# A change to a kernel

A Trainium2 kernel in raw Bass. Each change is traced through the code before it is run; then its result is given, and at the end why.

## The inputs

The reference program's inputs, by name, type and shape:

~~~text
x: float32 [8, 128, 128]
ctx_1024: float32 [8, 77, 128]
mask_1x1xSxS2_bk1: bool [1, 1, 128, 77]
L0_attn_ln_gamma: float32 [128]
L0_attn_ln_beta: float32 [128]
L0_attn_w_qkv: float32 [128, 384]
L0_attn_b_qkv: float32 [384]
L0_attn_w_out: float32 [128, 128]
L0_attn_b_out: float32 [128]
L0_xattn_Wq: float32 [128, 128]
L0_xattn_Wkv: float32 [128, 256]
L0_xattn_Wp: float32 [128, 128]
L0_xattn_bp: float32 [128]
L0_xattn_ln_g: float32 [8]
L0_xattn_ln_b: float32 [8]
L0_ffn_gate_w: float32 [8, 128]
L0_ffn_down_w: float32 [8, 64, 128]
L0_ffn_down_b: float32 [8, 64]
L0_ffn_up_w: float32 [8, 128, 64]
L0_ffn_up_b: float32 [8, 128]
L1_attn_ln_w: float32 [128]
L1_attn_ln_b: float32 [128]
L1_attn_r_w1: float32 [128, 64]
L1_attn_r_b1: float32 [64]
L1_attn_r_w2: float32 [64, 1]
L1_attn_r_b2: float32 [1]
L1_attn_Wq: float32 [128, 128]
L1_attn_bq: float32 [128]
L1_attn_Wk: float32 [128, 128]
L1_attn_bk: float32 [128]
L1_attn_Wv: float32 [128, 128]
L1_attn_bv: float32 [128]
L1_attn_Wo: float32 [128, 128]
L1_attn_bo: float32 [128]
L1_attn_in_w: float32 [128, 512]
L1_attn_conv_w: float32 [256, 4]
L1_attn_conv_b: float32 [256]
L1_attn_xproj_w: float32 [256, 40]
L1_attn_dt_w: float32 [8, 256]
L1_attn_dt_b: float32 [256]
L1_attn_A_log: float32 [256, 16]
L1_attn_Dp: float32 [256]
L1_attn_out_w: float32 [256, 128]
L1_xattn_W_q: float32 [128, 128]
L1_xattn_W_k: float32 [128, 128]
L1_xattn_W_v: float32 [128, 128]
L1_xattn_W_o: float32 [128, 128]
L1_ffn_gate_w: float32 [128, 8]
L1_ffn_Wg: float32 [8, 128, 256]
L1_ffn_Wu: float32 [8, 128, 256]
L1_ffn_Wd: float32 [8, 256, 128]
~~~

## The kernel

This version passes the check below. Parts that the changes do not touch are left out, as marked.

~~~python
from contextlib import ExitStack
import math
import numpy as np
import concourse.bass as bass
from concourse import mybir
F32 = mybir.dt.float32
BF16 = mybir.dt.bfloat16
U8 = mybir.dt.uint8
ALU = mybir.AluOpType
ACT = mybir.ActivationFunctionType
AX = mybir.AxisListType
B, T, D = 8, 128, 128
H, HD = 16, 8
G = 4
J = H // G
NU = B * G
NC = 77
VW = 32
HB = B // 2
E0, BN = 8, 64
KSEL = T // 4
TS = T - KSEL
DC, DS, DTR = 4, 16, 8
DIN = 2 * D
NH = DIN // 128
E1, IW = 8, 256
NI = IW // 128
EPS = 1e-5
MASKED = -1e30
K_PARTS = [(0, 32), (32, 64), (64, 96)] + [(n, n + 8) for n in range(96, B * H, 8)]
class Ring:
    def __init__(self, banks, full, copied, jobs):
        self.banks, self.full, self.copied, self.jobs = banks, full, copied, jobs
        self.index = {name: n for n, name in enumerate(jobs)}
        self.filled = self.emptied = 0
    def fill(self, pe, name):
        n, size = self.filled, len(self.banks)
        assert self.jobs[n] == name, (self.jobs[n], name)
        if n >= size:
            pe.wait_ge(self.copied, n - size + 1)
        self.filled += 1
        return self.banks[n % size]
    def take(self, reader, name):
        n = self.emptied
        assert self.jobs[n] == name, (self.jobs[n], name)
        reader.wait_ge(self.full, n + 1)
        self.emptied += 1
        return self.banks[n % len(self.banks)]
    def wait_copied(self, eng, *names):
        eng.wait_ge(self.copied, max(self.index[n] for n in names) + 1)
    def drain(self, pe):
        if self.filled:
            pe.wait_ge(self.copied, self.filled)
class Count:
    def __init__(self, sem):
        self.sem, self.n = sem, 0
    def then(self, ins):
        ins.then_inc(self.sem, 1)
        self.n += 1
        return self.n
# ... lines 61 to 85 left out
        self.xb_ready = sem(f"{name}_xb_ready")
ACT_JOBS = (["ctxT.0", "ctxT.1", "x0T.0", "x0T.1", "q1.0", "k1.0", "q1.1", "k1.1"]
            + ["x1T.0", "down3T", "up3T", "gate3T", "x1T.1", "k2.0", "k2.1", "q2T.0", "q2T.1"]
            + ["x2T.0"] + [f"hid.{t}.{c}" for c in range(2) for t in range(4)]
            + ["xnT.0", "xnT.1", "router.0", "router.1", "srow.0", "srow.1", "W5T", "xprojT", "Wdt.0", "Wdt.1", "k5.0", "k5.1", "v5.0", "v5.1", "xpT.0", "xpT.1"]
            + ["qa", "ka", "permT.0", "permT.1"] + [f"conv.{h}.{c}" for h in range(2) for c in range(2)]
            + [f"z.{h}.{c}" for h in range(2) for c in range(2)] + [f"delta.{h}.{c}" for h in range(2) for c in range(2)]
            + ["x4T.0", "x4T.1", "q5.0", "q5.1", "x5T.0"])
DVE_JOBS = (["v1.0", "v1.1", "kv.0", "kv.1", "kv.2", "kv.3", "q2.0", "q2.1"]
            + ["x2T.1", "logits8", "cT", "cexp", "up.0", "up.1", "scol"]
            + ["cumU", "va", "BC.0", "BC.1", "oaT", "dposA.0", "dposA.1", "dposS.0", "dposS.1", "dl.0", "dl.1", "x5T.1", "logits6"])
def build(nc, a, out):
    ctx = ExitStack()
    with ctx:
        _build(nc, ctx, a, out)
def _build(nc, ctx, a, out):
    def sb(name, shape, dt=F32):
        return ctx.enter_context(nc.sbuf_tensor(name, shape, dt))
    def sem(name):
        return ctx.enter_context(nc.semaphore(name))
    PS = ctx.enter_context(nc.psum_tensor("PS", [128, 8, 512], F32))
    ident = sb("ident", [128, 128])
    identb = sb("identb", [128, 128], BF16)
    before = sb("before", [128, 128])
    after = sb("after", [128, 128])
# ... lines 111 to 113 left out
    headmask = sb("headmask", [128, J])
# ... lines 115 to 117 left out
    earlier = sb("earlier", [8, 8, 8])
# ... lines 119 to 144 left out
    inw4 = sb("inw4", [128, 2 * DIN]); convw = sb("convw", [128, DIN, DC]); convb = sb("convb", [128, NH])
# ... lines 146 to 152 left out
    X = [sb(f"X{i}", [128, B, D]) for i in range(2)]
    XH = sb("XH", [128, B, D])
    XB = sb("XB", [128, B, D])
# ... lines 156 to 171 left out
    R = sb("R", [128, B, D]); st = sb("st", [128, B, 6]); mv = sb("mv", [128, B, 2]); ve = sb("ve", [128, B]); rstd = sb("rstd", [128, B])
# ... lines 173 to 177 left out
    aring = Ring([0, 1, 2, 3], sem("act_bank_full"), sem("act_bank_copied"), ACT_JOBS)
    dring = Ring([4, 5, 6, 7], sem("dve_bank_full"), sem("dve_bank_copied"), DVE_JOBS)
# ... lines 180 to 182 left out
    def event(name):
        if name not in ev:
            ev[name] = sem(name)
        return ev[name]
# ... lines 187 to 189 left out
    def bank4(i, p=128):
        return PS[0:p, i, :].rearrange("p (b t) -> p b t", b=4)
    x_src = a["x"].rearrange("b t d -> t b d")
    def col(ap):
        return ap.rearrange("(p o) -> p o", o=1)
    def row(ap, p=128):
        return ap.rearrange("(o n) -> o n", o=1).to_broadcast([p, ap.shape[0]])
# ... lines 197 to 233 left out
    def loaded(eng, *keys):
        for k in keys:
            eng.wait_ge(ld[k], need[k])
    def load(eng, *keys):
        for k in keys:
            for dst, src in loads[k]:
                eng.dma_start(dst, src, allow_slow_non_contiguous=True).then_inc(ld[k], 16)
    W768 = B * TS
    du = untransposed[:].rearrange("p (h n) -> p h n", h=NH)
    xc = V2full[:, 0:NH * W768].rearrange("p (h n) -> p h n", h=NH)
    zs = V2full[:, NH * W768:2 * NH * W768].rearrange("p (h n) -> p h n", h=NH)
    delta = big[:, 0:2 * W768].rearrange("p (h n) -> p h n", h=NH)
    def spare(t):
        return t[:].rearrange("p b d -> p (b d)")[:, 0:W768]
# ... lines 248 to 251 left out
    NDA, NDB, NHS, NHC = len(dA), len(dBu), len(hst), len(hC)
    kM2flat = kM2[:].rearrange("p j b n -> p (j b n)")
    Bsb = [kM2flat[:, i * W768:(i + 1) * W768] for i in range(2)]
    Csb = [kM2flat[:, 2 * W768:3 * W768], spare(XH)]
# ... lines 256 to 259 left out
    PADT = DC - 1 + T
    xpT = sb("xpT", [128, B, PADT])
# ... lines 262 to 265 left out
    pos = sb("pos", [128, B]); posa = sb("posa", [128, B])
    Perm = gt; PermT = eq
    qTa = ctxT[:].rearrange("p b t -> p (b t)")[:, 0:B * KSEL].rearrange("p (b k) -> p b k", b=B); kMa = PT[:].rearrange("p a j t -> p (a j t)")[:, 0:J * B * KSEL].rearrange("p (j b k) -> p j b k", j=J, b=B); va = R[:, 0:2, :]
    Pa = convw[:].rearrange("p n c -> p (n c)").rearrange("p (n k) -> p n k", k=KSEL)
    PaT = XB[:].rearrange("p b d -> p (b d)").rearrange("p (n k) -> p n k", k=KSEL)
    mxa = sb("mxa", [128, 2 * H]); sma = sb("sma", [128, 2 * H])
    oa, oaT = R[:, 2:4, :], R[:, 4:6, :]
    qGa = qG[:].rearrange("p i g t -> p (i g t)").rearrange("p (g b k) -> p g b k", g=G, b=B)
    Ebflat = Eb[0:96].rearrange("p a j t -> p (a j t)")
    sqb = sq[0:96].rearrange("p b d -> p (b d)").bitcast(BF16)
    BC, BC3 = Ebflat[:, 0:W768], Ebflat[:, W768:].bitcast(BF16)[:, 0:W768]
    BCh, BCm = sqb[:, 0:W768], sqb[:, W768:2 * W768]
    dpos = qc
# ... lines 279 to 290 left out
    def _(sp):
        load(sp, "x0", "a1")
        sp.wait_ge(event("upb_zero"), 1)
        load(sp, "l2", "l3", "l4", "l5", "ssm", "bc4", "g6")
        sp.wait_ge(dring.full, dring.index["dl.1"] + 1)
        sp.dma_start(Wg6, a["L1_ffn_Wg"].rearrange("e d n -> d e n")).then_inc(experts_loaded, 16)
        sp.dma_start(Wu6, a["L1_ffn_Wu"].rearrange("e d n -> d e n")).then_inc(experts_loaded, 16)
# ... lines 298 to 304 left out
    def _(pool):
        P_ = nc.gpsimd
        def step(ins):
            pool.wait_ge(pool_step.sem, pool_step.then(ins))
        def affine(t, op, pattern, multiplier=1):
            return P_.affine_select(out=t, in_=t, compare_op=op, fill=1.0, base=0, pattern=pattern,
                                    channel_multiplier=multiplier)
# ... lines 312 to 315 left out
        step(P_.memset(eps_col[:], EPS))
        affine(ident[:], ALU.not_equal, [[-1, 128]]).then_inc(const_ready, 1)
        pool.wait_ge(const_ready, 1)
        P_.memset(identb[:], 0.0)
# ... lines 320 to 336 left out
        def value_ones(*values):
            for v in values:
                ins = P_.memset(v[:, :, :, HD:VW], 0.0)
            step(ins)
            for v in values:
                ins = P_.memset(v[:, :, :, HD:HD + 1], 1.0)
            ins.then_inc(event("v_ones"), 1)
        powers = Count(ln_rstd)
        def rstds():
            for c in range(2):
                pool.wait_ge(ln_var, powers.n + 1)
                h = slice(c * HB, (c + 1) * HB)
                powers.then(P_.tensor_tensor(out=rstd[:, h], in0=ve[:, h], in1=neg_half[:], op=ALU.pow))
        def attention_pool(at, query_jobs, meanwhile={}, later=None):
            def queries(b):
                aring.wait_copied(pool, query_jobs[b // HB])
                if b >= 2:
                    pool.wait_ge(at.scores_ready, G * (b - 1))
                P_.tensor_tensor(out=qG[:, b % 2], in0=qT[:, b, :].rearrange("p (o t) -> p o t", o=1).to_broadcast([128, G, T]),
                                 in1=groupmask[:].rearrange("p (g o) -> p g o", o=1).to_broadcast([128, G, T]), op=ALU.mult)\
                    .then_inc(at.queries_ready, 1)
# ... lines 358 to 370 left out
        def wide(bias):
            return bias[:].rearrange("p (o n) -> p o n", o=1).to_broadcast([128, B, D])
# ... lines 373 to 375 left out
        def key_squares():
            dring.wait_copied(pool, "kv.3")
            P_.tensor_tensor(out=sq[0:NC], in0=qc[0:NC], in1=qc[0:NC], op=ALU.mult).then_inc(event("k_sq"), 1)
        k_parts = iter(K_PARTS)
        def key_rstds():
            if (part := next(k_parts, None)) is None:
                return
            n = slice(*part)
            pool.wait_ge(event("k_ss"), 2)
            P_.tensor_tensor(out=hr1[0:NC, n], in0=hvar[0:NC, n], in1=half_bh[0:NC, 0:n.stop - n.start], op=ALU.pow)\
                .then_inc(event("k_rstd"), 1)
        def residual1():
            loaded(pool, "x0", "x1", "a1")
            step(P_.tensor_tensor(out=XB[:], in0=X[0][:], in1=X[0][:], op=ALU.add))
            P_.tensor_tensor(out=XB[:], in0=XB[:], in1=wide(bo1), op=ALU.add).then_inc(at1.xb_ready, 1)
        def residual2():
            loaded(pool, "l2")
            P_.tensor_tensor(out=XB[:], in0=X[1][:], in1=wide(bp2), op=ALU.add).then_inc(at2.xb_ready, 1)
# ... lines 394 to 437 left out
    def _(act):
        A_ = nc.scalar.activation
        def step(ins):
            act.wait_ge(act_step.sem, act_step.then(ins))
        def copy_out(name, dst, view, func=ACT.Identity, **kw):
            A_(dst, view(aring.take(act, name)), func, **kw).then_inc(aring.copied, 1)
        def masked(name, dst, view, scale, shift):
            i = aring.take(act, name)
            for j in range(J):
                ins = A_(dst(j), view(i), ACT.Identity, scale=scale[:, j:j + 1],
                         **({"bias": shift[:, j:j + 1]} if shift is not None else {}))
            ins.then_inc(aring.copied, 1)
        def bank_full(i):
            return PS[:, i, :]
        def bank_ctx(i):
            return PS[:, i, 0:HB * NC].rearrange("p (b n) -> p b n", b=HB)
        def half(t, c):
            return t[:, c * HB:(c + 1) * HB, :]
        def attention_scalar(at, between):
            nk = at.nk
            for s in range(-1, NU + 16):
# ... lines 459 to 468 left out
                if s >= 6 and (s - 6) % G == 0 and (s - 6) // G < B:
                    b = (s - 6) // G
                    act.wait_ge(at.pv_done, G * b + G)
                    if b:
                        act.wait_ge(at.out_ready, b)
                    A_(outT[:], bank4(5 + b % 2), ACT.Copy).then_inc(at.outT_copied, 1)
                if s >= 12 and (s - 12) % G == 0 and (s - 12) // G < B:
                    b = (s - 12) // G
                    act.wait_ge(at.normedT_ready, b + 1)
                    if b >= 2:
                        act.wait_ge(at.proj_ready, b - 1)
                    A_(oNT[:, b % 2, :], PS[:, 7, 0:128], ACT.Copy).then_inc(at.normedT_copied, 1)
                if s in between:
                    between[s]()
        tables = iter(range(8))
        def table(func):
            k = next(tables)
            A_(table_out[:, k:k + 1], eps_col[:], func)
# ... lines 487 to 497 left out
        def x1_half():
            copy_out("x1T.0", half(xT, 0), bank4)
            copy_out("down3T", down3T[:], bank_full)
        def mixture_weights():
            copy_out("up3T", up3T[:], bank4)
            copy_out("gate3T", gate3T[:], lambda i: PS[:, i, 0:E0])
# ... lines 504 to 506 left out
        def key2_copies(c):
            masked(f"k2.{c}", lambda j: kM2[:, j, c * HB:(c + 1) * HB, :], bank_ctx, sc2, sh2)
        key2_copies(0)
        table(ACT.Sqrt)
        act.wait_ge(event("q_ss"), 1)
        A_(hr0[:], hss[:], ACT.Sqrt, scale=1.0 / HD, bias=eps_col[:]).then_inc(event("q_std"), 1)
        table(ACT.Exp)
        key2_copies(1)
# ... lines 515 to 517 left out
        dring.wait_copied(act, "logits8")
        A_(g8[:], g8[:], ACT.Exp).then_inc(event("gate3_exp"), 1)
        for c in range(2):
            for t in range(4):
# ... lines 522 to 540 left out
        act.wait_ge(event("small4"), 1)
        masked("ka", lambda j: kMa[:, j, :, :], lambda i: PS[:, i, 0:B * KSEL].rearrange("p (b k) -> p b k", b=B),
               headmask, mb4)
        for c in range(2):
            copy_out(f"permT.{c}", half(PermT, c), bank4)
        W384 = HB * TS
        def silu(name, dst, h, c):
            kw = {"bias": convb[:, h:h + 1]} if name == "conv" else {}
            copy_out(f"{name}.{h}.{c}", dst[:, h, c * W384:(c + 1) * W384], lambda i: PS[:, i, 0:W384], ACT.Silu, **kw)
        silu("conv", xc, 0, 0)
        act.wait_ge(event("pa_shifted"), 1)
        A_(Pa, Pa, ACT.Exp, scale=1 / math.sqrt(HD)).then_inc(event("pa_exp"), 1)
        loaded(act, "ssm")
        A_(Aneg[:], Alog[:], ACT.Exp).then_inc(event("a_exp"), 1)
        silu("conv", xc, 0, 1)
        for c in range(2):
            silu("conv", xc, 1, c)
        for h in range(NH):
            for c in range(2):
                silu("z", zs, h, c)
        for h in range(NH):
            for c in range(2):
                i = aring.take(act, f"delta.{h}.{c}")
                w = slice(c * W384, (c + 1) * W384)
                A_(sp_abs[:, h, w], PS[:, i, 0:W384], ACT.Abs, bias=dtb[:, h:h + 1])
                A_(sp_relu[:, h, w], PS[:, i, 0:W384], ACT.Relu, bias=dtb[:, h:h + 1]).then_inc(aring.copied, 1)
            act.wait_ge(aring.copied, aring.emptied)
            A_(sp_exp[:, h, :], sp_abs[:, h, :], ACT.Exp, scale=-1.0).then_inc(event("sp_exp"), 1)
        for h in range(NH):
            act.wait_ge(event("sp_exp"), h + 1)
            A_(sp_log[:, h, :], sp_exp[:, h, :], ACT.Ln, bias=1.0).then_inc(event("sp_log"), 1)
        def decay(n):
            s, h = n // NH, n % NH
            if n < NH:
                act.wait_ge(event("delta_ready"), n + 1)
            if n >= NDA:
                act.wait_ge(event("h_ready"), n - NDA + 1)
            A_(dA[n % NDA].rearrange("p (b t) -> p b t", b=B)[:, :, 1:TS],
               delta[:, h, :].rearrange("p (b t) -> p b t", b=B)[:, :, 1:TS],
               ACT.Exp, scale=Aneg[:, h, s:s + 1]).then_inc(event("dA_ready"), 1)
        for h in range(NH):
            decay(h)
        for s in range(DS):
            act.wait_ge(event("bc_ready"), s + 1)
            if s >= 2:
                act.wait_ge(event("dBu_ready"), NH * (s - 1))
            A_(Bsb[s % 2].rearrange("p (c n) -> p c n", c=2), PS[:, 4:6, 0:W384], ACT.Copy)\
                .then_inc(event("b_copied"), 1)
            if s >= 2:
                act.wait_ge(event("hC_ready"), NH * (s - 1))
            A_(Csb[s % 2].rearrange("p (c n) -> p c n", c=2), PS[:, 6:8, 0:W384], ACT.Copy)\
                .then_inc(event("c_copied"), 1)
            if s:
                for h in range(NH):
                    decay(NH * s + h)
        for c in range(2):
            copy_out(f"x4T.{c}", half(xT, c), bank4)
        for c in range(2):
            copy_out(f"q5.{c}", half(qT, c), bank4)
        attention_scalar(at5, {NU + 5: lambda: copy_out("x5T.0", half(xT, 0), bank4)})
        for k in range(E1 * NI * 2):
            if k == NI * 2:
                dring.wait_copied(act, "logits6")
                A_(aff[:], aff[:], ACT.Exp).then_inc(event("aff_exp"), 1)
            act.wait_ge(event("gate_ready"), k + 1)
            if k >= 4:
                act.wait_ge(event("hidden_ready"), k - 3)
            A_(silu6[k % 4], PS[:, k % 2, :], ACT.Silu).then_inc(event("silu_ready"), 1)
    @block.vector
    def _(dve):
        V_ = nc.vector
        def step(ins):
            dve.wait_ge(dve_step.sem, dve_step.then(ins))
        def take(name):
            return dring.take(dve, name)
        def bank_full(i, p=128, n=512):
            return PS[0:p, i, 0:n]
        def half(t, c):
            return t[:, c * HB:(c + 1) * HB, :]
        var_sent = Count(ln_var)
        def norm_stats(src, c):
            for b in range(c * HB, (c + 1) * HB):
                ins = V_.bn_stats(st[:, b, :], src[:, b, :])
            step(ins)
            for b in range(c * HB, (c + 1) * HB):
                ins = V_.bn_aggr(mv[:, b, :], st[:, b, :])
            step(ins)
            var_sent.then(V_.tensor_scalar(ve[:, c * HB:(c + 1) * HB], mv[:, c * HB:(c + 1) * HB, 1], EPS, None, ALU.add))
        def norm_apply(src, dst, done, c):
            norm_apply.taken += 1
            dve.wait_ge(ln_rstd, norm_apply.taken)
            for b in range(c * HB, (c + 1) * HB):
                ins = V_.tensor_scalar(dst[:, b, :], src[:, b, :], mv[:, b, 0:1], rstd[:, b:b + 1],
                                       ALU.subtract, ALU.mult)
            ins.then_inc(event(done), 1)
        norm_apply.taken = 0
        def centre(W, k):
            w = W.rearrange("p (h d) -> p h d", h=H)
            step(V_.tensor_reduce(wmean[:, k, :], w, axis=AX.X, op=ALU.add))
            step(V_.tensor_scalar(wmean[:, k, :], wmean[:, k, :], 1.0 / HD, None, ALU.mult))
            return V_.tensor_tensor(w, w, wmean[:, k, :].rearrange("p (h o) -> p h o", o=1).to_broadcast([128, H, HD]),
                                    ALU.subtract)
        def head_sums(rows, squares, sums):
            dve.wait_ge(event(squares), 1)
            V_.tensor_reduce(hss[0:rows], sq[0:rows].rearrange("p b (h d) -> p (b h) d", d=HD), axis=AX.X,
                             op=ALU.add).then_inc(event(sums), 1)
            dve.wait_ge(event(sums), 1)
            V_.tensor_scalar(hvar[0:rows], hss[0:rows], 1.0 / HD, EPS, ALU.mult, ALU.add).then_inc(event(sums), 1)
            dve.wait_ge(event(sums), 2)
        def head_scale(rows, rstds, done):
            V_.tensor_tensor(sq[0:rows].rearrange("p b (h d) -> p (b h) d", d=HD),
                             qc[0:rows].rearrange("p b (h d) -> p (b h) d", d=HD),
                             rstds[0:rows].rearrange("p (n o) -> p n o", o=1).to_broadcast([rows, B * H, HD]),
                             ALU.mult).then_inc(event(done), 1)
        def attention_vector(at, between):
            nk = at.nk
            def scores(u):
                return PS[:, u % 3, 0:J * nk].rearrange("p (j k) -> p j k", j=J)
            for s in range(-1, NU + 21):
                if s + 1 < NU:
                    u = s + 1
                    dve.wait_ge(at.scores_ready, u + 1)
                    if u >= 3:
                        dve.wait_ge(at.shifted, u - 2)
                    V_.tensor_reduce(mx[:, u % 3, :], scores(u), axis=AX.X, op=ALU.max).then_inc(at.max_ready, 1)
                def row_of(lag):
                    b = (s - lag) // G
                    return b if s >= lag and (s - lag) % G == 0 and b < B else None
# ... lines 669 to 715 left out
        def wide(v, shape):
            return v.rearrange("p (b o) -> p b o", o=1).to_broadcast(shape)
# ... lines 718 to 740 left out
        def weights2():
            loaded(dve, "l2")
            centre(Wq2[:], 1).then_inc(event("w2_centred"), 1)
            step(V_.tensor_reduce(dmask[:], ident[:].rearrange("p (h d) -> p d h", d=HD), axis=AX.X, op=ALU.add))
            step(V_.tensor_tensor(gbpick[:], gbrow2[:], dmask[:].rearrange("p (o d) -> p o d", o=1).to_broadcast([128, 2, HD]),
                                  ALU.mult))
            step(V_.tensor_reduce(gb2[:], gbpick[:], axis=AX.X, op=ALU.add))
            V_.tensor_scalar(sc2[:], headmask[:], gb2[:, 0:1], None, ALU.mult)
            V_.tensor_scalar(sh2[:], headmask[:], gb2[:, 1:2], None, ALU.mult).then_inc(event("small2"), 1)
        def weights5():
            loaded(dve, "l5")
            V_.tensor_scalar(maskneg[:], mask8[:], MASKED, None, ALU.mult)
            step(V_.tensor_reduce(nmasked[:], mask8[:], axis=AX.X, op=ALU.add))
            step(V_.tensor_scalar(anykey[:], nmasked[:], float(NC), None, ALU.is_lt))
        def key_variances():
            head_sums(NC, "k_sq", "k_ss")
# ... lines 757 to 811 left out
        for c in range(2):
            h = slice(c * HB, (c + 1) * HB)
            V_.tensor_tensor(half(R, c), half(X[0], c), bank4(take(f"up.{c}")), ALU.add).then_inc(dring.copied, 1)
            dve.wait_ge(dring.copied, dring.emptied)
            for b in range(c * HB, (c + 1) * HB):
# ... lines 817 to 832 left out
        aring.wait_copied(dve, "srow.1")
        V_.tensor_copy(scol[:], PS[:, take("scol"), 0:B]).then_inc(dring.copied, 1)
        dve.wait_ge(dring.copied, dring.emptied)
        V_.tensor_tensor(eq, Srow, wide(scol[:], [128, B, T]), ALU.is_equal).then_inc(event("equal_scores"), 1)
# ... lines 837 to 840 left out
        step(V_.tensor_tensor(rank[:], rank[:], ties[:], ALU.add))
        V_.tensor_scalar(unsel[:], rank[:], float(KSEL), None, ALU.is_ge).then_inc(event("unsel"), 1)
        V_.tensor_scalar(sel[:], rank[:], float(KSEL), None, ALU.is_lt)
        i = take("cumU")
# ... lines 845 to 851 left out
        loaded(dve, "l4", "ssm")
        V_.tensor_scalar(mb4[:], headmask[:], bqk4[:, 1:2], None, ALU.mult).then_inc(event("small4"), 1)
        V_.tensor_tensor(va, PS[:, take("va"), 0:256].rearrange("p (b n) -> p b n", b=2),
                         bv4[:].rearrange("p (o n) -> p o n", o=1).to_broadcast([128, 2, D]), ALU.add)\
# ... lines 856 to 866 left out
        step(V_.tensor_tensor(Pa, Pa, wide(sma[:], [128, 2 * H, KSEL]), ALU.mult))
        V_.transpose(PaT.rearrange("p n k -> p (n k)"), Pa.rearrange("p n k -> p (n k)")).then_inc(event("paT"), 1)
        W384 = HB * TS
        for c in range(2):
            V_.tensor_copy(BC[:, c * W384:(c + 1) * W384], PS[0:96, take(f"BC.{c}"), 0:W384]).then_inc(dring.copied, 1)
        dve.wait_ge(dring.copied, dring.emptied)
        step(V_.tensor_copy(BCh, BC))
# ... lines 874 to 876 left out
        V_.tensor_copy(BC3[32:64], BCm[32:64])
        V_.tensor_tensor(BC3[64:96], BC[64:96], BCm[64:96], ALU.subtract).then_inc(event("bc_parts"), 1)
        dve.wait_ge(event("a_exp"), 1)
        V_.tensor_scalar(Aneg[:], Aneg[:], -1.0, None, ALU.mult)
        for h in range(NH):
            dve.wait_ge(event("sp_exp"), h + 1)
            step(V_.tensor_scalar(sp_abs[:, h, :], sp_exp[:, h, :], 1.0, -1.0, ALU.add, ALU.add))
            step(V_.tensor_tensor(sp_abs[:, h, :], sp_exp[:, h, :], sp_abs[:, h, :], ALU.subtract))
            step(V_.tensor_tensor(sp_relu[:, h, :], sp_abs[:, h, :], sp_relu[:, h, :], ALU.add))
        for i in range(NDA):
            V_.memset(dA[i].rearrange("p (b t) -> p b t", b=B)[:, :, 0:1], 0.0)
        for h in range(NH):
            dve.wait_ge(event("sp_log"), h + 1)
            V_.tensor_tensor(delta[:, h, :], sp_log[:, h, :], sp_relu[:, h, :], ALU.add).then_inc(event("delta_ready"), 1)
        for h in range(NH):
            dve.wait_ge(event("delta_ready"), h + 1)
            V_.tensor_tensor(du[:, h, :], delta[:, h, :], xc[:, h, :], ALU.mult).then_inc(event("du_ready"), 1)
        dve.wait_ge(event("oa_ready"), 1)
        for c in range(4):
            ins = V_.tensor_copy(oa[32 * c:32 * c + 32, :, :],
                                 PS[32 * c:32 * c + 32, 4 + c, 0:256].rearrange("p (b n) -> p b n", b=2))
        ins.then_inc(event("oa_copied"), 1)
        def scan(m):
            dve.wait_ge(event("dBu_ready"), m + 1)
            dve.wait_ge(event("dA_ready"), m + 1)
            if m >= NHS:
                dve.wait_ge(event("hC_ready"), m - NHS + 1)
            V_.tensor_tensor_scan(hst[m % NHS], dA[m % NDA], dBu[m % NDB], 0.0, ALU.mult, ALU.add)\
                .then_inc(event("h_ready"), 1)
        for n in range(NH * DS):
            s, h = n // NH, n % NH
            dve.wait_ge(event("b_copied"), s + 1)
            if n < NH:
                dve.wait_ge(event("du_ready"), n + 1)
            if n >= NDB:
                dve.wait_ge(event("h_ready"), n - NDB + 1)
            V_.tensor_tensor(dBu[n % NDB], du[:, h, :], Bsb[s % 2], ALU.mult).then_inc(event("dBu_ready"), 1)
            if n >= 1:
                scan(n - 1)
        scan(NH * DS - 1)
        n = NH * DS - 1
        dve.wait_ge(event("c_copied"), DS)
        dve.wait_ge(event("h_ready"), n + 1)
        dve.wait_ge(event("hC_used"), n - NHC + 1)
        V_.tensor_tensor(hC[n % NHC], hst[n % NHS], Csb[(DS - 1) % 2], ALU.mult).then_inc(event("last_hC_ready"), 1)
        V_.tensor_copy(oaT, PS[:, take("oaT"), 0:256].rearrange("p (b t) -> p b t", b=2)).then_inc(dring.copied, 1)
        for h in range(NH):
            dve.wait_ge(event("hC_used"), NH * (DS - 1) + h + 1)
            V_.tensor_tensor(xc[:, h, :].rearrange("p (c n) -> p c n", c=2), PS[:, 2 * h:2 * h + 2, 0:W384],
                             zs[:, h, :].rearrange("p (c n) -> p c n", c=2), ALU.mult).then_inc(event("y_gated"), 1)
        loaded(dve, "bc4")
        for c in range(2):
# ... lines 929 to 932 left out
        for c in range(2):
            V_.tensor_copy(dpos[0:TS, c * HB:(c + 1) * HB, :],
                           PS[0:TS, take(f"dposS.{c}"), :].rearrange("p (b n) -> p b n", b=HB)).then_inc(dring.copied, 1)
        for c in range(2):
            i = take(f"dl.{c}")
# ... lines 938 to 943 left out
        attention_vector(at5, {})
        V_.tensor_copy(half(xT, 1), bank4(take("x5T.1"))).then_inc(dring.copied, 1)
        dve.wait_ge(at5.x_ready, B)
        for e in range(E1 + 1):
# ... lines 948 to 984 left out
    def _(pe):
        M_ = nc.tensor.matmul
        def fill(ring, name):
            return ring.fill(pe, name)
        def half(t, c):
            return t[:, c * HB:(c + 1) * HB, :]
        def flat(ap):
            return ap.rearrange("p b t -> p (b t)")
        def transposes(name, srcs, rows, cols, ring=aring):
            i = fill(ring, name)
            for k, src in enumerate(srcs):
                ins = nc.tensor.transpose(PS[0:cols, i, k * rows:(k + 1) * rows], src, ident[0:rows, 0:rows])
            ins.then_inc(ring.full, 1)
        def product(ring, name, lhsT, rhs, rows=128, cols=512):
            i = fill(ring, name)
            M_(PS[0:rows, i, 0:cols], lhsT, rhs, start=True, stop=True).then_inc(ring.full, 1)
        def row_products(ring, name, lhsTs, rhs, rows=128, width=D):
            i = fill(ring, name)
            for k, lhsT in enumerate(lhsTs):
                ins = M_(PS[0:rows, i, k * width:(k + 1) * width], lhsT, rhs, start=True, stop=True)
            ins.then_inc(ring.full, 1)
        def transposed_half(stage, c, X_, ready, per_half, ring=aring):
            pe.wait_ge(ready, per_half * (c + 1))
            transposes(f"{stage}.{c}", [X_[:, b, :] for b in range(c * HB, (c + 1) * HB)], 128, 128, ring)
        def x_transposed(stage, X_, ready, per_half):
            for c in range(2):
                transposed_half(stage, c, X_, ready, per_half)
# ... lines 1012 to 1029 left out
                def row_of(lag):
                    b = (s - lag) // G
                    return b if s >= lag and (s - lag) % G == 0 and b < B else None
# ... lines 1033 to 1085 left out
        def x1_half():
            transposed_half("x1T", 0, X[1], at1.x_ready, HB)
            loaded(pe, "l3")
            transposes("down3T", [down3[:, k, :] for k in range(4)], 128, 128)
        def mixture_weights():
            transposes("up3T", [up3[:, 2 * k:2 * k + 2, :].rearrange("p e c -> p (e c)") for k in range(4)], 128, 128)
            transposes("gate3T", [gate3[:]], E0, 128)
# ... lines 1093 to 1105 left out
        def hidden(c, ts):
            if c:
                dring.wait_copied(pe, "x2T.1")
            else:
                aring.wait_copied(pe, "x2T.0")
            for t in ts:
                product(aring, f"hid.{t}.{c}", down3T[:, t * 128:(t + 1) * 128], half(xT, c))
# ... lines 1113 to 1127 left out
        for c in range(2):
            pe.wait_ge(event("hid_scaled"), 4 * (c + 1))
            i = fill(dring, f"up.{c}")
            for b4 in range(HB):
# ... lines 1132 to 1135 left out
                ins = M_(dst, cT[:, b:b + 1].to_broadcast([128, 128]), upb3[:], start=False, stop=True)
            ins.then_inc(dring.full, 1)
        loaded(pe, "l4")
        x_transposed("xnT", XH, event("xh4"), 1)
# ... lines 1140 to 1147 left out
        for b in range(B):
            ins = nc.tensor.transpose(PS[:, i, b:b + 1], Srow[0:1, b, :], ident[0:1, 0:1])
        ins.then_inc(dring.full, 1)
        loaded(pe, "l5")
        transposes("W5T", [W5[:, k, :] for k in range(4)], 128, 128)
        loaded(pe, "ssm")
        i = fill(aring, "xprojT")
        for h in range(NH):
            ins = nc.tensor.transpose(PS[0:DTR, i, h * 128:(h + 1) * 128], xproj[:, h, 0:DTR], ident[:])
        ins.then_inc(aring.full, 1)
        aring.wait_copied(pe, "xprojT")
        for h in range(NH):
# ... lines 1160 to 1168 left out
        for c in range(2):
            i = fill(aring, f"xpT.{c}")
            for b4 in range(HB):
                ins = M_(PS[:, i, b4 * T:(b4 + 1) * T], XH[:, c * HB + b4, :], Perm[:, c * HB + b4, :], start=True, stop=True)
            ins.then_inc(aring.full, 1)
        loaded(pe, "ssm")
        pe.wait_ge(event("ssm_weights"), 1)
        aring.wait_copied(pe, "xpT.1")
        W384 = HB * TS
        chosen = xpT[:, :, DC - 1 + TS:]
# ... lines 1179 to 1181 left out
        for b in range(B):
            n, c = b // 4, b % 4
            ins = M_(PS[32 * c:32 * c + 32, i, n * D:(n + 1) * D], chosen[:, b, :], Wqkvo4[:, 2, :], start=True, stop=True)
        ins.then_inc(dring.full, 1)
        for c in range(2):
            transposes(f"permT.{c}", [Perm[:, b, :] for b in range(c * HB, (c + 1) * HB)], 128, 128)
        def conv(h, c):
            i = fill(aring, f"conv.{h}.{c}")
            for j in range(DC):
                ins = M_(PS[:, i, 0:W384], convin[:, j, 128 * h:128 * h + 128],
                         xpT[:, c * HB:(c + 1) * HB, j:j + TS], start=(j == 0), stop=(j == DC - 1))
            ins.then_inc(aring.full, 1)
        conv(0, 0)
        dring.drain(pe)
# ... lines 1196 to 1200 left out
                ins = M_(PS[32 * c:32 * c + 32, 4 + g, n * 128:(n + 1) * 128].rearrange("p (j k) -> p j k", j=J),
                         qGa[:, g, b, :], kMa[:, :, b, :], start=True, stop=True)
        ins.then_inc(event("sa_ready"), 1)
        conv(0, 1)
        for c in range(2):
            conv(1, c)
        for h in range(NH):
            for c in range(2):
                product(aring, f"z.{h}.{c}", inw4[:, DIN + 128 * h:DIN + 128 * h + 128],
                        xpT[:, c * HB:(c + 1) * HB, DC - 1:DC - 1 + TS], cols=W384)
        aring.wait_copied(pe, "conv.1.1")
        pe.wait_ge(event("pa_shifted"), 1)
        for c in range(2):
            w = slice(c * W384, (c + 1) * W384)
            i = fill(dring, f"BC.{c}")
            for h in range(NH):
                ins = M_(PS[0:96, i, 0:W384], xprojBC[:, h, :], xc[:, h, w], start=(h == 0), stop=(h == NH - 1))
            ins.then_inc(dring.full, 1)
        for h in range(NH):
            for c in range(2):
                i = fill(aring, f"delta.{h}.{c}")
                for k in range(NH):
                    ins = M_(PS[:, i, 0:W384], Wdt[:, k, 128 * h:128 * h + 128], xc[:, k, c * W384:(c + 1) * W384],
                             start=(k == 0), stop=(k == NH - 1))
                ins.then_inc(aring.full, 1)
        pe.wait_ge(event("paT"), 1)
        dring.drain(pe)
        for n in range(2):
            for hh in range(H):
                g, j = hh // J, hh % J
                for c in range(4):
                    r = slice(32 * c, 32 * c + 32)
                    ins = M_(PS[r, 4 + c, n * D + hh * HD:n * D + (hh + 1) * HD], PaT[r, 8 * g + 4 * n + j, :],
                             va[r, n, hh * HD:(hh + 1) * HD], start=True, stop=True)
        ins.then_inc(event("oa_ready"), 1)
        aring.drain(pe)
        for h in range(NH):
            for c in range(2):
                M_(PS[:, 2 * h + c, 0:W384], diagD[:, h, :], xc[:, h, c * W384:(c + 1) * W384], start=True, stop=False)
        pe.wait_ge(event("oa_copied"), 1)
        pe.wait_ge(event("bc_parts"), 1)
        def spread(s):
            if s:
                pe.wait_ge(event("b_copied"), s)
                pe.wait_ge(event("c_copied"), s)
            for k in range(2):
                for c in range(2):
                    ins = M_(PS[:, 4 + 2 * k + c, 0:W384], part_pick[:, DS * k + s:DS * k + s + 1].to_broadcast([96, 128]),
                             BC3[:, c * W384:(c + 1) * W384], start=True, stop=True)
            ins.then_inc(event("bc_ready"), 1)
        def accumulate(s):
            for h in range(NH):
                n = NH * s + h
                if n < NH * DS - 1:
                    pe.wait_ge(event("hC_ready"), n + 1)
                else:
                    pe.wait_ge(event("last_hC_ready"), 1)
                for c in range(2):
                    ins = M_(PS[:, 2 * h + c, 0:W384], ident[:], hC[n % NHC][:, c * W384:(c + 1) * W384], start=False,
                             stop=(s == DS - 1))
                ins.then_inc(event("hC_used"), 1)
        for s in range(DS):
            spread(s)
            if s >= 2:
                accumulate(s - 2)
        accumulate(DS - 2)
        pe.wait_ge(event("b_copied"), DS)
        pe.wait_ge(event("c_copied"), DS)
        i = fill(dring, "oaT")
        for n in range(2):
            ins = nc.tensor.transpose(PS[:, i, n * 128:(n + 1) * 128], oa[:, n, :], ident[:])
        ins.then_inc(dring.full, 1)
        accumulate(DS - 1)
        dring.wait_copied(pe, "oaT")
        for c in range(2):
            i = fill(dring, f"dposA.{c}")
            for b4 in range(HB):
                ins = M_(PS[TS:T, i, b4 * D:(b4 + 1) * D], oaT[:, c, 32 * b4:32 * b4 + 32], Wqkvo4[:, 3, :],
                         start=True, stop=True)
            ins.then_inc(dring.full, 1)
        pe.wait_ge(event("y_gated"), NH)
        for c in range(2):
            i = fill(dring, f"dposS.{c}")
            for b4 in range(HB):
                b = c * HB + b4
                for h in range(NH):
                    ins = M_(PS[0:TS, i, b4 * D:(b4 + 1) * D], xc[:, h, b * TS:(b + 1) * TS], outw4[:, h, :],
                             start=(h == 0), stop=(h == NH - 1))
            ins.then_inc(dring.full, 1)
        for c in range(2):
            dring.wait_copied(pe, f"dposS.{c}")
            i = fill(dring, f"dl.{c}")
            for b4 in range(HB):
                b = c * HB + b4
                ins = M_(PS[:, i, b4 * D:(b4 + 1) * D], PermT[:, b, :], dpos[:, b, :], start=True, stop=True)
            ins.then_inc(dring.full, 1)
        x_transposed("x4T", X[0], event("x4"), 1)
        for c in range(2):
            aring.wait_copied(pe, f"x4T.{c}")
            product(aring, f"q5.{c}", W5T[:, 0, :], half(xT, c))
        def gate_up(e, c):
            for i in range(NI):
                n = e * NI * 2 + NI * c + i
                if n >= 2:
                    pe.wait_ge(event("silu_ready"), n - 1)
                M_(PS[:, n % 2, :], Wg6[:, e, i * 128:(i + 1) * 128], half(xT, c), start=True, stop=True)\
                    .then_inc(event("gate_ready"), 1)
                if n >= 2:
                    pe.wait_ge(event("hidden_ready"), n - 1)
                M_(PS[:, 2 + n % 2, :], Wu6[:, e, i * 128:(i + 1) * 128], half(xT, c), start=True, stop=True)\
                    .then_inc(event("up_ready"), 1)
        def first_expert():
            pe.wait_ge(experts_loaded, 3 * 16)
            aring.drain(pe)
            gate_up(0, 0)
        pe.wait_ge(event("v_ones"), 3)
        attention_tensor(at5, {NU + 5: lambda: transposed_half("x5T", 0, X[1], at5.x_ready, HB), NU + 9: first_expert})
        loaded(pe, "g6")
        transposed_half("x5T", 1, X[1], at5.x_ready, HB, dring)
        dring.wait_copied(pe, "x5T.1")
        gate_up(0, 1)
        row_products(dring, "logits6", [xT[:, b, :] for b in range(B)], gate6[:], width=E1)
        def down(e):
            for c in range(2):
                if 2 * e + c >= 4:
                    pe.wait_ge(event("summed"), B * (e - 2) + HB * (c + 1))
                pe.wait_ge(event("hidden_ready"), NI * 2 * (e + 1))
                for b4 in range(HB):
                    b = c * HB + b4
                    for i in range(NI):
                        ins = M_(PS[:, 4 + (2 * e + c) % 4, b4 * D:(b4 + 1) * D], hidE[e % 2][:, i, b * T:(b + 1) * T],
                                 Wd6[:, NI * e + i, :], start=(i == 0), stop=(i == NI - 1))
                ins.then_inc(event("down_ready"), 1)
# ... lines 1334 to 1340 left out
_INS = [
# ... lines 1342 to 1350 left out
_SHAPE = (B, T, D)
def kernel(**inputs):
# ... lines 1353 to 1356 left out
    for name in _INS:
# ... lines 1358 to 1361 left out
        args[name] = nc.dram_tensor(f"in_{name}", x.shape, mybir.dt.from_np(x.dtype), kind="ExternalInput").ap()
    out = nc.dram_tensor("out_x", _SHAPE, F32, kind="ExternalOutput").ap()
# ... lines 1364 to 1366 left out
~~~

## The check

Each version is built for the chip and then run in the instruction-level simulator with its race detector on. The run must end, and the outputs must be finite and agree with the reference within bounds. A version can fail by a data race, a semaphore race, a deadlock, NaN or inf, wrong values, a read of memory that it has not written, or a refusal by the build. The simulator fills memory that was never written with NaN and refuses most reads of bytes that still belong to an earlier tile.

## Change 1, to the kernel above

~~~diff
--- before.py
+++ after.py
@@ -89,11 +89,11 @@
             + ["x2T.0"] + [f"hid.{t}.{c}" for c in range(2) for t in range(4)]
             + ["xnT.0", "xnT.1", "router.0", "router.1", "srow.0", "srow.1", "W5T", "xprojT", "Wdt.0", "Wdt.1", "k5.0", "k5.1", "v5.0", "v5.1", "xpT.0", "xpT.1"]
             + ["qa", "ka", "permT.0", "permT.1"] + [f"conv.{h}.{c}" for h in range(2) for c in range(2)]
-            + [f"z.{h}.{c}" for h in range(2) for c in range(2)] + [f"delta.{h}.{c}" for h in range(2) for c in range(2)]
+            + [f"delta.{h}.{c}" for h in range(2) for c in range(2)] + [f"z.{h}.{c}" for h in range(2) for c in range(2)]
             + ["x4T.0", "x4T.1", "q5.0", "q5.1", "x5T.0"])
 DVE_JOBS = (["v1.0", "v1.1", "kv.0", "kv.1", "kv.2", "kv.3", "q2.0", "q2.1"]
             + ["x2T.1", "logits8", "cT", "cexp", "up.0", "up.1", "scol"]
-            + ["cumU", "va", "BC.0", "BC.1", "oaT", "dposA.0", "dposA.1", "dposS.0", "dposS.1", "dl.0", "dl.1", "x5T.1", "logits6"])
+            + ["cumU", "va", "BC.0", "BC.1", "dposA.0", "dposA.1", "dposS.0", "dposS.1", "dl.0", "dl.1", "x5T.1", "logits6"])
 def build(nc, a, out):
     ctx = ExitStack()
     with ctx:
@@ -269,7 +269,8 @@
     Pa = convw[:].rearrange("p n c -> p (n c)").rearrange("p (n k) -> p n k", k=KSEL)
     PaT = XB[:].rearrange("p b d -> p (b d)").rearrange("p (n k) -> p n k", k=KSEL)
     mxa = sb("mxa", [128, 2 * H]); sma = sb("sma", [128, 2 * H])
-    oa, oaT = R[:, 2:4, :], R[:, 4:6, :]
+    oaT = R[:, 4:6, :]
+    oa_heads = Pa
     qGa = qG[:].rearrange("p i g t -> p (i g t)").rearrange("p (g b k) -> p g b k", g=G, b=B)
     Ebflat = Eb[0:96].rearrange("p a j t -> p (a j t)")
     sqb = sq[0:96].rearrange("p b d -> p (b d)").bitcast(BF16)
@@ -544,20 +545,17 @@
         for c in range(2):
             copy_out(f"permT.{c}", half(PermT, c), bank4)
         W384 = HB * TS
-        def silu(name, dst, h, c):
-            kw = {"bias": convb[:, h:h + 1]} if name == "conv" else {}
-            copy_out(f"{name}.{h}.{c}", dst[:, h, c * W384:(c + 1) * W384], lambda i: PS[:, i, 0:W384], ACT.Silu, **kw)
-        silu("conv", xc, 0, 0)
+        def conv_silu(h, c):
+            copy_out(f"conv.{h}.{c}", xc[:, h, c * W384:(c + 1) * W384], lambda i: PS[:, i, 0:W384], ACT.Silu,
+                     bias=convb[:, h:h + 1])
+        conv_silu(0, 0)
         act.wait_ge(event("pa_shifted"), 1)
         A_(Pa, Pa, ACT.Exp, scale=1 / math.sqrt(HD)).then_inc(event("pa_exp"), 1)
         loaded(act, "ssm")
         A_(Aneg[:], Alog[:], ACT.Exp).then_inc(event("a_exp"), 1)
-        silu("conv", xc, 0, 1)
-        for c in range(2):
-            silu("conv", xc, 1, c)
-        for h in range(NH):
-            for c in range(2):
-                silu("z", zs, h, c)
+        conv_silu(0, 1)
+        for c in range(2):
+            conv_silu(1, c)
         for h in range(NH):
             for c in range(2):
                 i = aring.take(act, f"delta.{h}.{c}")
@@ -569,6 +567,9 @@
         for h in range(NH):
             act.wait_ge(event("sp_exp"), h + 1)
             A_(sp_log[:, h, :], sp_exp[:, h, :], ACT.Ln, bias=1.0).then_inc(event("sp_log"), 1)
+        for h in range(NH):
+            for c in range(2):
+                copy_out(f"z.{h}.{c}", zs[:, h, c * W384:(c + 1) * W384], lambda i: PS[:, i, 0:W384], ACT.Copy)
         def decay(n):
             s, h = n // NH, n % NH
             if n < NH:
@@ -578,21 +579,24 @@
             A_(dA[n % NDA].rearrange("p (b t) -> p b t", b=B)[:, :, 1:TS],
                delta[:, h, :].rearrange("p (b t) -> p b t", b=B)[:, :, 1:TS],
                ACT.Exp, scale=Aneg[:, h, s:s + 1]).then_inc(event("dA_ready"), 1)
-        for h in range(NH):
-            decay(h)
+        def copy_spread(s, ready, copied, bank, dst):
+            act.wait_ge(event(ready), s + 1)
+            A_(dst[s % 2].rearrange("p (c n) -> p c n", c=2), PS[:, bank:bank + 2, 0:W384], ACT.Copy)\
+                .then_inc(event(copied), 1)
         for s in range(DS):
-            act.wait_ge(event("bc_ready"), s + 1)
             if s >= 2:
                 act.wait_ge(event("dBu_ready"), NH * (s - 1))
-            A_(Bsb[s % 2].rearrange("p (c n) -> p c n", c=2), PS[:, 4:6, 0:W384], ACT.Copy)\
-                .then_inc(event("b_copied"), 1)
+            copy_spread(s, "b_ready", "b_copied", 4, Bsb)
+            if s == 0:
+                for h in range(NH):
+                    decay(h)
             if s >= 2:
                 act.wait_ge(event("hC_ready"), NH * (s - 1))
-            A_(Csb[s % 2].rearrange("p (c n) -> p c n", c=2), PS[:, 6:8, 0:W384], ACT.Copy)\
-                .then_inc(event("c_copied"), 1)
+            copy_spread(s, "c_ready", "c_copied", 6, Csb)
             if s:
                 for h in range(NH):
                     decay(NH * s + h)
+        A_(zs[:], zs[:], ACT.Silu).then_inc(event("z_ready"), 1)
         for c in range(2):
             copy_out(f"x4T.{c}", half(xT, c), bank4)
         for c in range(2):
@@ -883,6 +887,14 @@
             step(V_.tensor_scalar(sp_abs[:, h, :], sp_exp[:, h, :], 1.0, -1.0, ALU.add, ALU.add))
             step(V_.tensor_tensor(sp_abs[:, h, :], sp_exp[:, h, :], sp_abs[:, h, :], ALU.subtract))
             step(V_.tensor_tensor(sp_relu[:, h, :], sp_abs[:, h, :], sp_relu[:, h, :], ALU.add))
+            if h == 0:
+                dve.wait_ge(event("oa_ready"), 1)
+                for n in range(2):
+                    ins = V_.tensor_tensor(oa_heads[:, 16 * n:16 * n + 16, :].rearrange("p (c j) q -> p c j q", c=4),
+                                           PS[:, 4:8, n * 128:(n + 1) * 128].rearrange("p c (j q) -> p c j q", j=J),
+                                           headmask[:].rearrange("p (a j b) -> p a j b", a=1, b=1).to_broadcast([128, 4, J, KSEL]),
+                                           ALU.mult)
+                ins.then_inc(event("oa_masked"), 1)
         for i in range(NDA):
             V_.memset(dA[i].rearrange("p (b t) -> p b t", b=B)[:, :, 0:1], 0.0)
         for h in range(NH):
@@ -891,11 +903,6 @@
         for h in range(NH):
             dve.wait_ge(event("delta_ready"), h + 1)
             V_.tensor_tensor(du[:, h, :], delta[:, h, :], xc[:, h, :], ALU.mult).then_inc(event("du_ready"), 1)
-        dve.wait_ge(event("oa_ready"), 1)
-        for c in range(4):
-            ins = V_.tensor_copy(oa[32 * c:32 * c + 32, :, :],
-                                 PS[32 * c:32 * c + 32, 4 + c, 0:256].rearrange("p (b n) -> p b n", b=2))
-        ins.then_inc(event("oa_copied"), 1)
         def scan(m):
             dve.wait_ge(event("dBu_ready"), m + 1)
             dve.wait_ge(event("dA_ready"), m + 1)
@@ -919,7 +926,9 @@
         dve.wait_ge(event("h_ready"), n + 1)
         dve.wait_ge(event("hC_used"), n - NHC + 1)
         V_.tensor_tensor(hC[n % NHC], hst[n % NHS], Csb[(DS - 1) % 2], ALU.mult).then_inc(event("last_hC_ready"), 1)
-        V_.tensor_copy(oaT, PS[:, take("oaT"), 0:256].rearrange("p (b t) -> p b t", b=2)).then_inc(dring.copied, 1)
+        V_.tensor_reduce(oaT.rearrange("p n (c q) -> p (n c) q", c=4), oa_heads.rearrange("p (b j) q -> p b q j", j=J),
+                         axis=AX.X, op=ALU.add).then_inc(event("oaT_ready"), 1)
+        dve.wait_ge(event("z_ready"), 1)
         for h in range(NH):
             dve.wait_ge(event("hC_used"), NH * (DS - 1) + h + 1)
             V_.tensor_tensor(xc[:, h, :].rearrange("p (c n) -> p c n", c=2), PS[:, 2 * h:2 * h + 2, 0:W384],
@@ -1204,10 +1213,6 @@
         conv(0, 1)
         for c in range(2):
             conv(1, c)
-        for h in range(NH):
-            for c in range(2):
-                product(aring, f"z.{h}.{c}", inw4[:, DIN + 128 * h:DIN + 128 * h + 128],
-                        xpT[:, c * HB:(c + 1) * HB, DC - 1:DC - 1 + TS], cols=W384)
         aring.wait_copied(pe, "conv.1.1")
         pe.wait_ge(event("pa_shifted"), 1)
         for c in range(2):
@@ -1226,28 +1231,30 @@
         pe.wait_ge(event("paT"), 1)
         dring.drain(pe)
         for n in range(2):
-            for hh in range(H):
-                g, j = hh // J, hh % J
-                for c in range(4):
-                    r = slice(32 * c, 32 * c + 32)
-                    ins = M_(PS[r, 4 + c, n * D + hh * HD:n * D + (hh + 1) * HD], PaT[r, 8 * g + 4 * n + j, :],
-                             va[r, n, hh * HD:(hh + 1) * HD], start=True, stop=True)
+            for c in range(4):
+                r = slice(32 * c, 32 * c + 32)
+                for g in range(G):
+                    ins = M_(PS[32 * g:32 * g + 32, 4 + c, n * 128:(n + 1) * 128].rearrange("p (j q) -> p j q", j=J),
+                             va[r, n, 32 * g:32 * g + 32], PaT[r, 8 * g + 4 * n:8 * g + 4 * n + 4, :], start=True, stop=True)
         ins.then_inc(event("oa_ready"), 1)
+        for h in range(NH):
+            for c in range(2):
+                product(aring, f"z.{h}.{c}", inw4[:, DIN + 128 * h:DIN + 128 * h + 128],
+                        xpT[:, c * HB:(c + 1) * HB, DC - 1:DC - 1 + TS], cols=W384)
         aring.drain(pe)
         for h in range(NH):
             for c in range(2):
                 M_(PS[:, 2 * h + c, 0:W384], diagD[:, h, :], xc[:, h, c * W384:(c + 1) * W384], start=True, stop=False)
-        pe.wait_ge(event("oa_copied"), 1)
+        pe.wait_ge(event("oa_masked"), 1)
         pe.wait_ge(event("bc_parts"), 1)
         def spread(s):
-            if s:
-                pe.wait_ge(event("b_copied"), s)
-                pe.wait_ge(event("c_copied"), s)
-            for k in range(2):
+            for k, (copied, ready) in enumerate((("b_copied", "b_ready"), ("c_copied", "c_ready"))):
+                if s:
+                    pe.wait_ge(event(copied), s)
                 for c in range(2):
                     ins = M_(PS[:, 4 + 2 * k + c, 0:W384], part_pick[:, DS * k + s:DS * k + s + 1].to_broadcast([96, 128]),
                              BC3[:, c * W384:(c + 1) * W384], start=True, stop=True)
-            ins.then_inc(event("bc_ready"), 1)
+                ins.then_inc(event(ready), 1)
         def accumulate(s):
             for h in range(NH):
                 n = NH * s + h
@@ -1264,14 +1271,10 @@
             if s >= 2:
                 accumulate(s - 2)
         accumulate(DS - 2)
+        accumulate(DS - 1)
         pe.wait_ge(event("b_copied"), DS)
         pe.wait_ge(event("c_copied"), DS)
-        i = fill(dring, "oaT")
-        for n in range(2):
-            ins = nc.tensor.transpose(PS[:, i, n * 128:(n + 1) * 128], oa[:, n, :], ident[:])
-        ins.then_inc(dring.full, 1)
-        accumulate(DS - 1)
-        dring.wait_copied(pe, "oaT")
+        pe.wait_ge(event("oaT_ready"), 1)
         for c in range(2):
             i = fill(dring, f"dposA.{c}")
             for b4 in range(HB):
~~~

### Trace

1. The diff, hunk by hunk.
- Job lists: `z.*` moves after `delta.*`; `oaT` leaves `DVE_JOBS`.
- `oa` is removed; `oa_heads = Pa` aliases `convw`, shape [128, 32, 32].
- ACT: the z Silu is dropped; z becomes a Copy after `sp_log`; `copy_spread` waits on `b_ready`/`c_ready`; `zs` Silu runs in place after the loop and raises `z_ready`.
- DVE: a masked multiply from banks 4:8 into `oa_heads` raises `oa_masked`; the `oa` copy goes; a reduce into `oaT` raises `oaT_ready`; a wait on `z_ready` is added.
- PE: new attention-output matmuls; z products follow `oa_ready`; `spread` raises two events; the transpose job goes; `dposA` waits on `oaT_ready`.

2. ACT ring order. PE fills conv.*, delta.0.0 to delta.1.1, then z.0.0 to z.1.1. ACT takes them in the same order, so both asserts hold. z.0.0 reuses the bank of delta.0.0, and `fill` waits for `copied`, raised by the Relu that follows the Abs read. `aring.drain(pe)` precedes the `diagD` matmuls into banks 0 to 3, so the z copies are finished by then.

3. Is there a cycle? DVE waits on `oa_ready` at h == 0. PE raises it after the delta fills, `paT` and `dring.drain(pe)`. `paT` and the BC copies come earlier on DVE. The delta fills need earlier ACT copies, and ACT's `pa_shifted` wait is unchanged. The z copies on ACT follow `sp_log`, which needs only ACT's own `sp_exp`. At s == 0 ACT waits on `b_ready` ≥ 1. That needs the z copies (earlier on ACT), `oa_masked` and `bc_parts`, which DVE raises before it needs `sp_log`. `decay(0)` needs `delta_ready`, which needs `sp_log`, already issued. At the tail, `accumulate(15)` needs `last_hC_ready`, which needs `c_copied` 16 and `hC_used`. DVE issues the reduce next, and `z_ready` follows `decay(31)`, which needs `h_ready` from earlier scans. Every wait has an earlier producer.

4. New matmul operands. `va[r, n, 32g:32g+32]` is [32, 32] and `PaT[r, 8g+4n:8g+4n+4, :]` is [32, 4, 32]. The output covers partitions 32g to 32g+31 and 128 columns. For n=0, c=0, g=0: bank 4, partitions 0-31, columns 0-127. For n=1, c=3, g=3: bank 7, partitions 96-127, columns 128-255, `PaT` rows 28-31. Row tile c always writes bank 4+c. The Trainium skill, "PSUM — Partial Sum Buffer", allows different column tiles in one bank at once and forbids that for different row tiles; each bank here has one row tile. Every matmul has `start=True, stop=True`, and clearing written-bits leaves data in place. Columns 0-255 of banks 4 to 7 are fully written.

5. Values. The old code paired head hh = 4g+j with `PaT` row 8g+4n+j and `va` columns 8hh to 8hh+7. The new output at partition 32g+dd, column (j, q), sums `va[k, 32g+dd] * PaT[k, j, q]` over keys. Partition p belongs to head p//8 = 4g + dd//8, so only j = dd//8 is wanted. The lines that build `headmask` are left out. Its printed use, `masked("ka", ...)` with per-partition scale `headmask[:, j]` against a `qGa` group, fits a selector of j within a group. `oa_heads` row 16n+4c+j is read back as b = 4n+c, and `oaT` as `(n c) q`. `dposA.c` reads `oaT[:, c, 32*b4:...]` for batch 4c+b4, which matches. The layout is consistent.

6. Overwriting `Pa`. The last DVE reader is `V_.transpose(...).then_inc(event("paT"), 1)`. PE waits on `paT` before raising `oa_ready`, and DVE waits on `oa_ready`. The `convw` readers already preceded the first write to `Pa`. The operands are one PSUM input, an SBUF broadcast and an SBUF output, with three free dims, which is legal on DVE.

7. Banks 4 to 7 against `spread(0)`. `pe.wait_ge(event("oa_masked"), 1)` precedes it. The increment sits on the n=1 multiply, the same arrangement as the removed copy loop. No ACT access to these banks falls before `b_ready`.

8. Does the reduce read finished `oa_heads`? The chain is `oa_masked` → PE → `b_ready` → ACT → `b_copied` → DVE wait, well before the reduce. The read is ordered. `R[:, 4:6]` receives `oaT` at the same program point as before, and PE waits on `oaT_ready`.

9. Split spread. For s=1, k=0, PE waits on `b_copied` ≥ 1 before rewriting banks 4 and 5; for k=1 it waits on `c_copied` ≥ 1 before banks 6 and 7. ACT reads banks 4:6 while PE writes 6 and 7, which are distinct. For s=15 the waits are 15 and 15, and both ready events end at 16. The `dBu_ready` and `hC_ready` guards on `Bsb` and `Csb` are kept. Before `dposA`, PE waits on both copies at 16. With `oaT` gone the later ring jobs shift by one bank within 4 to 7; `dposA.0` waits for a copy count already met by the drain.

10. `zs` on ACT: copies, then an in-place Silu. Is that same-engine read-after-write ordered? The copies raise `aring.copied`, PE drains the ring, `spread(0)` raises `b_ready`, and ACT waits on it. This chain orders it. DVE reads `zs` after `z_ready`. The later z write lands in `V2full`; `dA`, `dBu`, `hst`, `hC` and `sp_*` are defined in lines left out. The passing code kept `zs` live from before delta until `y_gated`, and the new live range lies inside that one.

11. `Aneg`. DVE negates it without an increment; `decay` waits on `delta_ready`, raised by a later DVE instruction. Moving `decay(0)` and `decay(1)` later keeps that wait. `memset` of `dA` column 0 is unchanged relative to the scans.

12. Removed waits. `dring.wait_copied(pe, "oaT")` is replaced by `oaT_ready`. SP's wait uses `dring.index["dl.1"]`, which follows the new list. `bc_ready` and `oa_copied` have no printed waiter left. Pool's part of the scan is left out; its printed counterparts `hC_ready`, `c_copied` and `hC_used` keep their counts. Three events are removed or replaced and five added, a small growth.

13. Weighing. No printed line gives a race, a cycle or a wrong index. The riskiest new access is the DVE write into `oa_heads` over `Pa` while reading banks 4 to 7. It is closed by `dve.wait_ge(event("oa_ready"), 1)` behind `pe.wait_ge(event("paT"), 1)`, and on the other side by `pe.wait_ge(event("oa_masked"), 1)`. The remaining exposure is the `headmask` content and the four-bank PSUM read pattern. The version is expected to pass.

Verdict before the run: it passes the check (chance of passing: 80 in 100).

### Result

The version passed the check.

## Why change 1 passed

A near version failed with a data race:

~~~text
PsumBankConflict: PSUM bank conflict (core 0): PE WRITE(PS) and the earlier PE WRITE(PS) both use PSUM bank 6, partitions 0-31, and nothing orders them: the earlier instruction is PE instruction #941 and engine PE is only synchronized with PE instructions through #936. PSUM collision: two Tensor Engine matmuls from different row tiles (stationary operands at SBUF partitions 0 and 32, tiling mode 32x32) write the same PSUM bank quadrant (partitions 0-31 and 0-31) without ordering. The PE array runs different row tiles of one tiling mode concurrently; on trn2 this is NRT error 1004 (PSUM_COLLISION) at 4 or more fp32 columns per matmul and silently wrong sums at 1-2 columns.
[cut]
~~~

From that version to this one (the hunks that bear on the fault; one other is left out):

~~~diff
--- before.py
+++ after.py
@@ -888,4 +888,12 @@
             step(V_.tensor_tensor(sp_abs[:, h, :], sp_exp[:, h, :], sp_abs[:, h, :], ALU.subtract))
             step(V_.tensor_tensor(sp_relu[:, h, :], sp_abs[:, h, :], sp_relu[:, h, :], ALU.add))
+            if h == 0:
+                dve.wait_ge(event("oa_ready"), 1)
+                for n in range(2):
+                    ins = V_.tensor_tensor(oa_heads[:, 16 * n:16 * n + 16, :].rearrange("p (c j) q -> p c j q", c=4),
+                                           PS[:, 4:8, n * 128:(n + 1) * 128].rearrange("p c (j q) -> p c j q", j=J),
+                                           headmask[:].rearrange("p (a j b) -> p a j b", a=1, b=1).to_broadcast([128, 4, J, KSEL]),
+                                           ALU.mult)
+                ins.then_inc(event("oa_masked"), 1)
         for i in range(NDA):
             V_.memset(dA[i].rearrange("p (b t) -> p b t", b=B)[:, :, 0:1], 0.0)
@@ -896,11 +904,4 @@
             dve.wait_ge(event("delta_ready"), h + 1)
             V_.tensor_tensor(du[:, h, :], delta[:, h, :], xc[:, h, :], ALU.mult).then_inc(event("du_ready"), 1)
-        dve.wait_ge(event("oa_ready"), 1)
-        for n in range(2):
-            ins = V_.tensor_tensor(oa_heads[:, 16 * n:16 * n + 16, :].rearrange("p (c j) q -> p c j q", c=4),
-                                   PS[:, 6 + n, :].rearrange("p (c j q) -> p c j q", c=4, j=J),
-                                   headmask[:].rearrange("p (a j b) -> p a j b", a=1, b=1).to_broadcast([128, 4, J, KSEL]),
-                                   ALU.mult)
-        ins.then_inc(event("oa_masked"), 1)
         def scan(m):
             dve.wait_ge(event("dBu_ready"), m + 1)
@@ -1238,11 +1235,16 @@
                 r = slice(32 * c, 32 * c + 32)
                 for g in range(G):
-                    ins = M_(PS[32 * g:32 * g + 32, 6 + n, c * 128:(c + 1) * 128].rearrange("p (j q) -> p j q", j=J),
+                    ins = M_(PS[32 * g:32 * g + 32, 4 + c, n * 128:(n + 1) * 128].rearrange("p (j q) -> p j q", j=J),
                              va[r, n, 32 * g:32 * g + 32], PaT[r, 8 * g + 4 * n:8 * g + 4 * n + 4, :], start=True, stop=True)
         ins.then_inc(event("oa_ready"), 1)
+        for h in range(NH):
+            for c in range(2):
+                product(aring, f"z.{h}.{c}", inw4[:, DIN + 128 * h:DIN + 128 * h + 128],
+                        xpT[:, c * HB:(c + 1) * HB, DC - 1:DC - 1 + TS], cols=W384)
         aring.drain(pe)
         for h in range(NH):
             for c in range(2):
                 M_(PS[:, 2 * h + c, 0:W384], diagD[:, h, :], xc[:, h, c * W384:(c + 1) * W384], start=True, stop=False)
+        pe.wait_ge(event("oa_masked"), 1)
         pe.wait_ge(event("bc_parts"), 1)
         def spread(s):
@@ -1250,6 +1252,4 @@
                 if s:
                     pe.wait_ge(event(copied), s)
-                elif k:
-                    pe.wait_ge(event("oa_masked"), 1)
                 for c in range(2):
                     ins = M_(PS[:, 4 + 2 * k + c, 0:W384], part_pick[:, DS * k + s:DS * k + s + 1].to_broadcast([96, 128]),
~~~

The exposed place is the new attention-output matmuls on PE. Their operands `va[r, n, ...]` and `PaT[r, ...]` start at partition `32 * c`, so c is the row tile, and the output `32 * g:32 * g + 32` makes g the column tile. The deciding rule is in the Trainium skill, "PSUM — Partial Sum Buffer": different column tiles may use one bank at the same time, different row tiles may not, and software must keep them apart. The message states the same rule.

The near version wrote `PS[32 * g:32 * g + 32, 6 + n, c * 128:(c + 1) * 128]`. For n = 0 all four row tiles land in bank 6. c = 0, g = 0 and c = 1, g = 0 both write partitions 0-31, with stationary operands at partitions 0 and 32, the pair the message describes, four matmuls apart in loop order. Disjoint columns do not separate them, and no wait stands between them.

This version writes `PS[32 * g:32 * g + 32, 4 + c, n * 128:(n + 1) * 128]`, so each of banks 4 to 7 sees one row tile, as `PS[r, 4 + c, ...]` did in the original kernel. The DVE read became `PS[:, 4:8, ...]`, and `pe.wait_ge(event("oa_masked"), 1)` now precedes both halves of `spread(0)`, which rewrite all four banks; removing it was not run.

On a chip. No chip run of this version is shown, and a pass in the simulator leaves that open.

The trace in hindsight. Step 4 decided it: "Row tile c always writes bank 4+c", tested against the row-tile rule. Step 7 closed the reuse by `spread(0)`. Step 13 named the `oa_heads` write as riskiest; the near run points to the bank index instead.

Step 12 is false in "Three events are removed or replaced": two are, `bc_ready` and `oa_copied`, against five added.

Step 5 rested on a guess about `headmask`, whose lines are left out; steps 10 and 12 rested on left-out aliases and Pool's scan code. Step 7 leaned on the removed loop's arrangement. The pass settles, for the simulator, the `headmask` doubt and the four-bank PSUM read.

To carry over. When matmuls on 32-partition slices have their operands swapped or their PSUM destination re-indexed, check that the bank index follows the operands' start partition, the row tile. Unordered writes from two row tiles of one tiling mode into one bank quadrant collide even in disjoint columns.
